# Moving the output split, V split and last batch's row transpose to later slots, and reordering the slots of four engines in the attention pipeline

A Trainium2 kernel in raw Bass, reviewed for correctness before it was run.

## The reference

~~~python
import numpy as np
import jax
import jax.numpy as jnp
def _softmax(x, axis=-1):
    return jax.nn.softmax(x, axis=axis)
def _gelu(x):
    return jax.nn.gelu(x, approximate=True)
def _silu(x):
    return jax.nn.silu(x)
def _sigmoid(x):
    return jax.nn.sigmoid(x)
def _layernorm(x, axis=-1, eps=1e-05):
    m = jnp.mean(x, axis=axis, keepdims=True)
    v = jnp.var(x, axis=axis, keepdims=True)
    return (x - m) / jnp.sqrt(v + eps)
def _scatter_add(tgt, idx, src, axis=0):
    return tgt.at[idx].add(src)
def _segment_sum(src, seg, n):
    return jax.ops.segment_sum(src, seg, n)
kernel_name = 'mk_flamingo_gated_d2_seqx_r8_3d45a7'
def setup_inputs(seed: int=0):
    np.random.seed(seed)
    _w = jnp.asarray
    def _rec_inputs():
        import jax
        import jax.numpy as jnp
        _rk = jax.random.key(seed)
        x = -0.000125 + 0.9999 * jax.random.normal(jax.random.fold_in(_rk, 1), (8, 128, 512), jnp.float32)
        _lenS = 128 - jax.random.randint(jax.random.fold_in(_rk, 7), (8,), 0, max(1, 128 // 4) + 1, jnp.int32)
        _lenS2 = 128 - jax.random.randint(jax.random.fold_in(_rk, 8), (8,), 0, max(1, 128 // 4) + 1, jnp.int32)
        _ctx_4096P = jax.random.normal(jax.random.fold_in(_rk, 11), (8, 16, 512), jnp.float32)
        _ctx_4096c = jax.random.dirichlet(jax.random.fold_in(_rk, 511), 0.3 * jnp.ones((16,), jnp.float32), (8, 128))
        _ctx_4096t = jnp.einsum('bsk,bkd->bsd', _ctx_4096c, _ctx_4096P)
        _ctx_4096t = _ctx_4096t * jax.lax.rsqrt(jnp.mean(jnp.square(_ctx_4096t)) + 1e-12) * 0.953939
        ctx_4096 = -1.52775e-05 + 0.999936 * (_ctx_4096t + 0.3 * jax.random.normal(jax.random.fold_in(_rk, 611), (8, 128, 512), jnp.float32))
        _validS = jnp.arange(128)[None, :] < _lenS[:, None]
        _validS2 = jnp.arange(128)[None, :] < _lenS2[:, None]
        _causal = jnp.tril(jnp.ones((128, 128), dtype=bool))
        mask_1x1xSxS2_ff0 = jnp.where(jnp.ones((1, 1, 128, 128), dtype=bool), 0.0, -1000000000.0).astype(jnp.float32)
        _g = jax.random.normal(jax.random.fold_in(_rk, 9001), (2, 2), jnp.float32)
        _g = jnp.sign(_g) * jnp.maximum(jnp.abs(_g), 1.0) + (_g == 0) * 1.0
        g_xattn = _g[0]
        g_ffn = _g[1]
        return (x, ctx_4096, mask_1x1xSxS2_ff0, g_xattn, g_ffn)
    x, ctx_4096, mask_1x1xSxS2_ff0, g_xattn, g_ffn = _rec_inputs()
    def _L0_xattn_setup():
        import jax, jax.numpy as jnp
        import numpy as np
        H = 8
        C = 2
        def _autocorrelation(Q, K, V):
            B, L, D = Q.shape
            d = D // H
            q = Q.reshape(B, L, H, d).transpose(0, 2, 1, 3)
            k = K.reshape(B, L, H, d).transpose(0, 2, 1, 3)
            v = V.reshape(B, L, H, d).transpose(0, 2, 1, 3)
            qf = jnp.fft.fft(q, axis=2)
            kf = jnp.fft.fft(k, axis=2)
            corr = jnp.fft.ifft(qf * jnp.conj(kf), axis=2).real
            topk = int(C * np.log(L))
            w, idx = jax.lax.top_k(corr.transpose(0, 1, 3, 2), topk)
            w = jax.nn.softmax(w, axis=-1)
            pos = jnp.arange(L)[:, None]
            out = jnp.zeros_like(v)
            for i in range(topk):
                g = jnp.minimum(idx[:, :, None, :, i] + pos, L - 1)
                out = out + w[:, :, None, :, i] * jnp.take_along_axis(v, g, axis=2)
            return out.transpose(0, 2, 1, 3).reshape(B, L, D)
        key = jax.random.key(seed)
        k1, k2, k3 = jax.random.split(key, 3)
        B, L, D = (16, 64, 512)
        Q = jax.random.normal(k1, (B, L, D), dtype=jnp.float32)
        K = jax.random.normal(k2, (B, L, D), dtype=jnp.float32)
        V = jax.random.normal(k3, (B, L, D), dtype=jnp.float32)
        return {'Q': Q, 'K': K, 'V': V}
    _L0_xattn_all = _L0_xattn_setup()
    _L0_xattn_in = {k: v for k, v in _L0_xattn_all.items() if k in ()}
    del _L0_xattn_all
    def _L0_ffn_setup():
        import jax, jax.numpy as jnp
        import numpy as np
        BATCH, TOK, DIM, OUT = (4, 256, 512, 512)
        E, R, TOP_K = (8, 16, 2)
        SCALING = 16.0 / R
        key = jax.random.key(seed)
        ks = jax.random.split(key, 6)
        return {'x': jax.random.normal(ks[0], (BATCH, TOK, DIM), dtype=jnp.float32), 'W_base': jax.random.normal(ks[1], (OUT, DIM), dtype=jnp.float32) / np.sqrt(DIM), 'b_base': jax.random.normal(ks[2], (OUT,), dtype=jnp.float32) * 0.01, 'W_gate': jax.random.normal(ks[3], (E, DIM), dtype=jnp.float32) * 0.01, 'A': jax.random.normal(ks[4], (E, R, DIM), dtype=jnp.float32) / np.sqrt(DIM), 'B': jax.random.normal(ks[5], (OUT, OUT // OUT * R * 0 + R), dtype=jnp.float32)[None].repeat(E, 0) * 0.0 + jax.random.normal(ks[5], (E, OUT, R), dtype=jnp.float32) * 0.02}
    _L0_ffn_all = _L0_ffn_setup()
    _L0_ffn_in = {k: v for k, v in _L0_ffn_all.items() if k in ('W_base', 'b_base', 'W_gate', 'A', 'B')}
    del _L0_ffn_all
    def _L1_xattn_setup():
        import jax, jax.numpy as jnp
        import numpy as np
        B, Q, K, D = (1, 128, 6404, 512)
        H, KVH, HD = (32, 8, 128)
        GROUPS = H // KVH
        EPS = 1e-05
        def _rmsnorm(x, w):
            xf = x.astype(jnp.float32)
            var = jnp.mean(xf * xf, axis=-1, keepdims=True)
            return (xf * jax.lax.rsqrt(var + EPS)).astype(x.dtype) * w
        key = jax.random.key(seed)
        ks = jax.random.split(key, 8)
        s = 0.02
        return {'hidden_states': jax.random.normal(ks[0], (B, Q, D), jnp.float32), 'cross_attention_states': jax.random.normal(ks[1], (B, K, D), jnp.float32), 'attention_mask': jnp.zeros((B, 1, Q, K), jnp.float32), 'Wq': jax.random.normal(ks[2], (H * HD, D), jnp.float32) * s, 'Wk': jax.random.normal(ks[3], (KVH * HD, D), jnp.float32) * s, 'Wv': jax.random.normal(ks[4], (KVH * HD, D), jnp.float32) * s, 'Wo': jax.random.normal(ks[5], (D, H * HD), jnp.float32) * s, 'q_norm_w': jnp.ones((HD,), jnp.float32), 'k_norm_w': jnp.ones((HD,), jnp.float32)}
    _L1_xattn_all = _L1_xattn_setup()
    _L1_xattn_in = {k: v for k, v in _L1_xattn_all.items() if k in ('Wq', 'Wk', 'Wv', 'Wo', 'q_norm_w', 'k_norm_w')}
    del _L1_xattn_all
    def _L1_ffn_setup():
        import jax, jax.numpy as jnp
        import numpy as np
        B_, S, D_IN, D_OUT = (4, 256, 512, 512)
        N, RANK, ALPHA = (8, 16, 32)
        SCALE = ALPHA / RANK
        key = jax.random.key(seed)
        kx, ka, kb, kw, kbias = jax.random.split(key, 5)
        x = jax.random.normal(kx, (B_, S, D_IN), dtype=jnp.float32)
        lora_A = jax.random.normal(ka, (N, RANK, D_IN), dtype=jnp.float32) * (1.0 / np.sqrt(D_IN))
        lora_B = jax.random.normal(kb, (N, D_OUT, RANK), dtype=jnp.float32) * (1.0 / np.sqrt(RANK))
        W = jax.random.normal(kw, (D_OUT, D_IN), dtype=jnp.float32) * (1.0 / np.sqrt(D_IN))
        bias = jax.random.normal(kbias, (D_OUT,), dtype=jnp.float32) * 0.01
        lora_weights = jnp.full((N,), 1.0 / N, dtype=jnp.float32)
        return {'x': x, 'lora_A': lora_A, 'lora_B': lora_B, 'W': W, 'bias': bias, 'lora_weights': lora_weights}
    _L1_ffn_all = _L1_ffn_setup()
    _L1_ffn_in = {k: v for k, v in _L1_ffn_all.items() if k in ('lora_A', 'lora_B', 'W', 'bias', 'lora_weights')}
    del _L1_ffn_all
    return {'x': x, 'ctx_4096': ctx_4096, 'mask_1x1xSxS2_ff0': mask_1x1xSxS2_ff0, 'g_xattn': g_xattn, 'g_ffn': g_ffn, 'L0_ffn_W_base': _L0_ffn_in['W_base'], 'L0_ffn_b_base': _L0_ffn_in['b_base'], 'L0_ffn_W_gate': _L0_ffn_in['W_gate'], 'L0_ffn_A': _L0_ffn_in['A'], 'L0_ffn_B': _L0_ffn_in['B'], 'L1_xattn_Wq': _L1_xattn_in['Wq'], 'L1_xattn_Wk': _L1_xattn_in['Wk'], 'L1_xattn_Wv': _L1_xattn_in['Wv'], 'L1_xattn_Wo': _L1_xattn_in['Wo'], 'L1_xattn_q_norm_w': _L1_xattn_in['q_norm_w'], 'L1_xattn_k_norm_w': _L1_xattn_in['k_norm_w'], 'L1_ffn_lora_A': _L1_ffn_in['lora_A'], 'L1_ffn_lora_B': _L1_ffn_in['lora_B'], 'L1_ffn_W': _L1_ffn_in['W'], 'L1_ffn_bias': _L1_ffn_in['bias'], 'L1_ffn_lora_weights': _L1_ffn_in['lora_weights']}
def reference(x, ctx_4096, mask_1x1xSxS2_ff0, g_xattn, g_ffn, L0_ffn_W_base, L0_ffn_b_base, L0_ffn_W_gate, L0_ffn_A, L0_ffn_B, L1_xattn_Wq, L1_xattn_Wk, L1_xattn_Wv, L1_xattn_Wo, L1_xattn_q_norm_w, L1_xattn_k_norm_w, L1_ffn_lora_A, L1_ffn_lora_B, L1_ffn_W, L1_ffn_bias, L1_ffn_lora_weights):
    import jax
    import jax.numpy as jnp
    def _L0_xattn_ref(Q, K, V):
        import jax, jax.numpy as jnp
        import numpy as np
        H = 8
        C = 2
        def _autocorrelation(Q, K, V):
            B, L, D = Q.shape
            d = D // H
            q = Q.reshape(B, L, H, d).transpose(0, 2, 1, 3)
            k = K.reshape(B, L, H, d).transpose(0, 2, 1, 3)
            v = V.reshape(B, L, H, d).transpose(0, 2, 1, 3)
            qf = jnp.fft.fft(q, axis=2)
            kf = jnp.fft.fft(k, axis=2)
            corr = jnp.fft.ifft(qf * jnp.conj(kf), axis=2).real
            topk = int(C * np.log(L))
            w, idx = jax.lax.top_k(corr.transpose(0, 1, 3, 2), topk)
            w = jax.nn.softmax(w, axis=-1)
            pos = jnp.arange(L)[:, None]
            out = jnp.zeros_like(v)
            for i in range(topk):
                g = jnp.minimum(idx[:, :, None, :, i] + pos, L - 1)
                out = out + w[:, :, None, :, i] * jnp.take_along_axis(v, g, axis=2)
            return out.transpose(0, 2, 1, 3).reshape(B, L, D)
        return _autocorrelation(Q, K, V)
    def _L0_ffn_ref(x, W_base, b_base, W_gate, A, B):
        import jax, jax.numpy as jnp
        import numpy as np
        BATCH, TOK, DIM, OUT = (4, 256, 512, 512)
        E, R, TOP_K = (8, 16, 2)
        SCALING = 16.0 / R
        result = jnp.einsum('bnd,od->bno', x, W_base) + b_base
        logits = jnp.einsum('bnd,ed->bne', x, W_gate)
        probs = jax.nn.softmax(logits.astype(jnp.float32), axis=-1)
        top_p, top_i = jax.lax.top_k(probs, TOP_K)
        top_p = top_p / jnp.sum(top_p, axis=-1, keepdims=True)
        top_p = top_p.astype(x.dtype)
        route_w = jnp.sum(jax.nn.one_hot(top_i, E, dtype=x.dtype) * top_p[..., None], axis=-2)
        h = jnp.einsum('bnd,erd->bner', x, A)
        hw = h * route_w[..., None]
        delta = jnp.einsum('bner,eor->bno', hw, B)
        return result + delta * SCALING
    def _L1_xattn_ref(hidden_states, cross_attention_states, attention_mask, Wq, Wk, Wv, Wo, q_norm_w, k_norm_w):
        import jax, jax.numpy as jnp
        import numpy as np
        B, Q, K, D = (1, 128, 6404, 512)
        H, KVH, HD = (32, 8, 128)
        GROUPS = H // KVH
        EPS = 1e-05
        def _rmsnorm(x, w):
            xf = x.astype(jnp.float32)
            var = jnp.mean(xf * xf, axis=-1, keepdims=True)
            return (xf * jax.lax.rsqrt(var + EPS)).astype(x.dtype) * w
        bsz, q_len, _ = hidden_states.shape
        kv_len = cross_attention_states.shape[1]
        q = (hidden_states @ Wq.T).reshape(bsz, q_len, H, HD).transpose(0, 2, 1, 3)
        k = (cross_attention_states @ Wk.T).reshape(bsz, kv_len, KVH, HD).transpose(0, 2, 1, 3)
        v = (cross_attention_states @ Wv.T).reshape(bsz, kv_len, KVH, HD).transpose(0, 2, 1, 3)
        q = _rmsnorm(q, q_norm_w)
        k = jnp.repeat(k, GROUPS, axis=1)
        v = jnp.repeat(v, GROUPS, axis=1)
        k = _rmsnorm(k, k_norm_w)
        scale = 1.0 / np.sqrt(HD)
        scores = jnp.einsum('bhqd,bhkd->bhqk', q, k) * scale
        scores = scores + attention_mask[:, :, :, :kv_len]
        probs = jax.nn.softmax(scores.astype(jnp.float32), axis=-1).astype(q.dtype)
        out = jnp.einsum('bhqk,bhkd->bhqd', probs, v)
        out = out.transpose(0, 2, 1, 3).reshape(bsz, q_len, H * HD)
        return out @ Wo.T
    def _L1_ffn_ref(x, lora_A, lora_B, W, bias, lora_weights):
        import jax, jax.numpy as jnp
        import numpy as np
        B_, S, D_IN, D_OUT = (4, 256, 512, 512)
        N, RANK, ALPHA = (8, 16, 32)
        SCALE = ALPHA / RANK
        h = jnp.einsum('bsd,nrd->nbsr', x, lora_A)
        coef = (SCALE * lora_weights)[:, None, None]
        lora_out = jnp.einsum('nbsr,nor->bso', h, lora_B * coef)
        base = jnp.einsum('bsd,od->bso', x, W) + bias
        return base + lora_out
    x = x + jnp.tanh(g_xattn[0]) * _L0_xattn_ref(_layernorm(x, axis=-1), ctx_4096, ctx_4096)
    x = x + jnp.tanh(g_ffn[0]) * _L0_ffn_ref(_layernorm(x, axis=-1), L0_ffn_W_base, L0_ffn_b_base, L0_ffn_W_gate, L0_ffn_A, L0_ffn_B)
    x = x + jnp.tanh(g_xattn[1]) * _L1_xattn_ref(_layernorm(x, axis=-1), ctx_4096, mask_1x1xSxS2_ff0, L1_xattn_Wq, L1_xattn_Wk, L1_xattn_Wv, L1_xattn_Wo, L1_xattn_q_norm_w, L1_xattn_k_norm_w)
    x = x + jnp.tanh(g_ffn[1]) * _L1_ffn_ref(_layernorm(x, axis=-1), L1_ffn_lora_A, L1_ffn_lora_B, L1_ffn_W, L1_ffn_bias, L1_ffn_lora_weights)
    return x
_drawn_inputs = setup_inputs
def setup_inputs(seed=0):
    import zlib
    import numpy as np
    out = dict(_drawn_inputs(seed))
    spreads = {'g_ffn': (-1.0, 0.2),
     'L1_xattn_q_norm_w': (1.0, 0.6),
     'L1_xattn_k_norm_w': (1.0, 0.6),
     'L1_ffn_lora_weights': (0.125, 0.2)}
    factors = {'L0_ffn_b_base': 8.0, 'L1_ffn_bias': 8.0}
    for name, (base, spread) in spreads.items():
        noise = np.random.default_rng([zlib.crc32(name.encode()), seed]).standard_normal(out[name].shape)
        drawn = base * np.exp(spread * noise) if base else spread * noise
        out[name] = jnp.asarray(drawn.astype(out[name].dtype))
    for name, factor in factors.items():
        out[name] = (out[name] * factor).astype(out[name].dtype)
    return out
~~~

## The kernel before

This version passed the check below.

Parts that the change does not touch are left out, as marked.

~~~python
from contextlib import ExitStack
import concourse.bass as bass
from concourse import mybir
F32 = mybir.dt.float32
F32R = mybir.dt.float32r
ALU = mybir.AluOpType
ACT = mybir.ActivationFunctionType
AX = mybir.AxisListType
P = 128
B = 8
D = 512
CH = D // P
G = 8
HG = 4
E = 8
R = 16
ER = E * R
TOPK = 9
BL = P // 32
NEG = -(2.0 ** 127)
LN_EPS = 1e-5
RMS_EPS = 1e-5
(K_FWD, V_RE, V_IM, W_RE, W_IM, C_INV1, C_INV2, O_INV1, O_INV2, IDENT) = range(10)
N_DFT = 10
def need(eng, sem, value, hold=False):
    if isinstance(value, int) and value <= 0:
        return
    eng.wait_ge(sem, value)
    if hold and not isinstance(value, int):
        eng.nop(nofuse=True)
def cols(start, n):
    return slice(start, start + n) if isinstance(start, int) else bass.ds(start, n)
def flamingo_kernel(nc, x, ctx_n, ctx_t, mask, gates, dft_d, wbase_d, wag_d, bb_d, bcat_d,
                    wq_d, wkv_d, wo_d, qn_d, kn_d, lA_d, lB_d, lw_d, w1_d, b1_d, out):
    N = G * B
    RING = 4
    WKV_AT, WO_AT = 0, 3
    WQ_AT = {1: (0,), 2: (1,), 4: (2,), 5: (3,)}
    FOLD = N - B
    STAT, NORM, TURN, FEED = N - B + 4, N - B + 5, N - B + 6, N - B + 7
    CLOSING = N - 2
    with ExitStack() as top:
        def sem(name):
            return top.enter_context(nc.semaphore(name))
        def sb(name, shape, dt=F32):
            return top.enter_context(nc.sbuf_tensor(name, shape, dt))
        pair = [top.enter_context(nc.psum_tensor(f"pair{i}", [P, 1024], F32)) for i in range(4)]
        bank = [pair[i // 2][:, i % 2 * 512:(i % 2 + 1) * 512] for i in range(8)]
        with ExitStack() as first:
            def early(name, shape):
                return first.enter_context(nc.sbuf_tensor(name, shape, F32))
# ... lines 52 to 115 left out
        with ExitStack() as routing:
            wag = routing.enter_context(nc.sbuf_tensor("wag", [P, CH, ER + E], F32))
# ... lines 118 to 170 left out
        qk_dram = [nc.dram_tensor(f"qk_scratch{i}", (BL, P // BL, BL, (HG + 1) * P // BL), F32, kind="Internal").ap()
                   for i in range(2)]
        p_dram = [nc.dram_tensor(f"p_scratch{i}", (BL, P // BL, BL, HG * P // BL), F32, kind="Internal").ap()
# ... lines 174 to 176 left out
        CUTS = (0, 1, 3, B)
# ... lines 178 to 285 left out
        PICK = 4
        WARM = 10
        ROUTE = 6
        H = P // 2
        def xb(b):
            return xres[:, b * D:(b + 1) * D]
        def has(b):
            return 0 <= b < B
        def on(n):
            return 0 <= n < N
        def batch(n, first):
# ... lines 297 to 308 left out
        with nc.Block() as block:
            @block.sync
            def _(sp):
# ... lines 312 to 387 left out
                for n in range(-1, N + 1):
                    g, b = n // B, n % B
                    if on(n + 1):
                        write_qk(n + 1)
                    if on(n - 1):
                        write_probs(n - 1)
                    if on(n + 1):
                        read_qk(n + 1)
                    if on(n - 1):
                        read_probs(n - 1)
                    if n > 0 and g + 2 < G:
                        if b == WKV_AT + 1:
                            load_wkv(g + 2)
                        for c in WQ_AT.get(b - 1, ()):
                            load_wq(g + 2, c)
                    if n > 0 and g + 1 < G and b == WO_AT + 1:
                        for h in range(HG):
                            load_wo(g + 1, h)
# ... lines 406 to 424 left out
            def _(pool):
# ... lines 426 to 476 left out
                def low_wq(g, c):
                    k = g % 2 * CH + c
                    pool.wait_ge(wq_h, CH * g + c + 1)
                    if g == 1 and c == 0:
                        pool.wait_ge(w_fwd, 2 * B)
                        pool.wait_ge(h_out, B)
# ... lines 483 to 485 left out
                def low_wo(g, h):
                    pool.wait_ge(wo_h, HG * g + h + 1)
                    if g == 0 and h == 0:
                        pool.wait_ge(w_norm, B)
                        pool.wait_ge(h_out, B)
                    pool.tensor_tensor(wo_lo[:, h, :], wo_raw[:, h, :], wo_hi[:, h, :].bitcast(F32),
                                       ALU.subtract).then_inc(wo_l, 1)
                def norm_probs(n):
                    need(pool, recip, n + 1)
                    pool.tensor_tensor(prob[:], prob[:], erec[:].unsqueeze(2).broadcast_to([P, BL, P]),
                                       ALU.mult).then_inc(normed, 1)
                def inverse_norms(n):
                    need(pool, qk_ss, n + 1)
                    pool.tensor_scalar(qkse[:], qkss[:], P * RMS_EPS, None, ALU.add).then_inc(qk_eps, 1)
                    need(pool, qk_eps, n + 1)
                    need(pool, qk_nat, n)
                    pool.tensor_tensor(qkr[:], qkse[:], neghalf[:, 0:HG + 1], ALU.pow).then_inc(qk_root, 1)
                def a_slot(b):
                    if b == 3:
                        low_wkv(0)
                    if b in (4, 5):
                        for c in (2 * b - 8, 2 * b - 7):
                            low_wq(0, c)
                    if b > 0:
                        low_turned_ctx(b)
                    lag_weights(b)
                    if b == 0:
                        f_scale(2)
                        low_turned_ctx(0)
                    if has(b - 2):
                        add_bias(b - 2)
                    if has(b - 1):
                        h_scale(b - 1)
                    if has(b - 3):
                        low_rows(b - 3)
                    if has(b - 2):
                        g_scale(b - 2)
                    sums(b)
                    if b > 0 and has(b + 2):
                        f_scale(b + 2)
                def slot(n):
                    g = n // B
                    following = on(n) and on(n + B)
                    b = batch(n, STAT)
                    if b is not None:
                        k = b % 2
                        pool.wait_ge(d_stats, 2 * b + 2)
                        pool.tensor_scalar(d_mv[:, k, 1:2], d_mv[:, k, 1:2], LN_EPS, None,
                                           ALU.add).then_inc(d_root, 1)
                        pool.wait_ge(d_root, 2 * b + 1)
                        pool.tensor_tensor(d_rstd[:, k:k + 1], d_mv[:, k, 1:2], neghalf[:, 0:1],
                                           ALU.pow).then_inc(d_root, 1)
                    if on(n - 1):
                        norm_probs(n - 1)
                    if following and n % B == WKV_AT:
                        low_wkv(g + 1)
                    if following:
                        for c in WQ_AT.get(n % B, ()):
                            low_wq(g + 1, c)
                    c = chunk(n, FOLD + 2)
                    if c is not None:
                        pool.wait_ge(we_h, c + 1)
                        pool.tensor_tensor(we_lo[:, c, :], w1[:, c, :], we_hi[:, c, :].bitcast(F32),
                                           ALU.subtract).then_inc(we_l, 1)
                    if n == 1:
                        g_scale(B - 1)
                    if n == 2:
                        low_rows(B - 1)
                    if on(n) and n % B == WO_AT:
                        for h in range(HG):
                            low_wo(g, h)
                    if on(n + 2):
                        inverse_norms(n + 2)
                    b = batch(n, NORM)
                    if b is not None:
                        pool.wait_ge(coefd, 3)
                        pool.wait_ge(d_norm, b + 1)
                        pool.tensor_tensor(xb(b), xb(b), bg, ALU.add).then_inc(d_bias, 1)
                f_scale(0)
                f_scale(1)
                for b in range(B - 1):
                    a_slot(b)
                low_turned_ctx(7)
                low_rows(4)
                lag_weights(7)
                add_bias(5)
                h_scale(6)
                g_scale(5)
                sums(7)
                inverse_norms(0)
                add_bias(6)
                h_scale(7)
                low_rows(5)
                g_scale(6)
                add_bias(7)
                inverse_norms(1)
                low_rows(6)
                inverse_norms(2)
                low_wkv(1)
                slots(slot)
            @block.scalar
            def _(act):
                def normalise(dst, b, sc, root, done):
                    act.wait_ge(root, 3 * b + 3)
                    act.activation(dst, xb(b), ACT.Identity, bias=sc[:, 1:2], scale=sc[:, 0:1]).then_inc(done, 1)
                def high_turned_ctx(b):
                    act.wait_ge(ld_ct, 16 * b + 16)
                    act.activation(cT_hi[:, :, b * P:(b + 1) * P], ctxt[:], ACT.Copy).then_inc(ct_hi, 1)
                def copy_spectrum(b):
                    need(act, c_prod, 2 * b)
                    act.wait_ge(k_fwd, 3 * b + 1)
                    act.activation(kfa[:, 0, :], k_banks[0], ACT.Copy).then_inc(k_copied, 1)
                def copy_swapped(b):
                    act.activation(kfa[0:H, 1, :], k_banks[0][H:P, :], ACT.Copy).then_inc(k_copied, 1)
                    act.activation(kfa[H:P, 1, :], k_banks[0][0:H, :], ACT.Copy).then_inc(k_copied, 1)
                def copy_quarter(b, i):
                    need(act, o_prod, 4 * (b - 1))
                    act.wait_ge(k_fwd, 3 * b + 2 + i)
                    act.activation(kfb[:, b % 2 * 2 + i, :], k_banks[1 - i], ACT.Copy).then_inc(k_copied, 1)
                def lag_exponents(b):
                    act.wait_ge(picked, PICK * b + 1)
                    act.activation(ntop[:], top8[:, :, 0], ACT.Copy, scale=-1.0).then_inc(top_neg, 1)
                    act.wait_ge(top_neg, b + 1)
                    act.wait_ge(picked, PICK * b + 2)
                    for j in range(CH):
                        act.activation(corr_bank[:, j * P:(j + 1) * P], corr_bank[:, j * P:(j + 1) * P], ACT.Exp,
                                       bias=ntop[:, j:j + 1]).then_inc(e_lag, 1)
                def copy_lags(b):
# ... lines 614 to 624 left out
                def copy_hw(b):
                    act.wait_ge(hw_trans, b + 1)
                    act.activation(hwT[:], h_bank[:, 0:P], ACT.Copy).then_inc(hw_copied, 1)
                def high_rows(b):
                    act.wait_ge(g_trans, b + 1)
                    need(act, g_lo, b)
# ... lines 631 to 640 left out
                def high_wq(g, c):
                    act.wait_ge(ld_wq[c], 16 * g + 16)
                    need(act, qkv_done, B * (g - 1))
                    if g == 1 and c == 0:
                        act.wait_ge(h_out, B)
                    act.activation(wq_hi[g % 2 * CH + c], wq_raw[:, c, :], ACT.Copy).then_inc(wq_h, 1)
                def high_wo(g, h):
                    act.wait_ge(ld_wo[h], 16 * g + 16)
                    need(act, y_done, B * g)
                    if g == 0 and h == 0:
                        act.wait_ge(o_prod, 4 * B)
                    act.activation(wo_hi[:, h, :], wo_raw[:, h, :], ACT.Copy).then_inc(wo_h, 1)
                def high_out(n):
                    need(act, o_done, n + 1)
                    need(act, y_done, n)
                    act.activation(oT_hi[:], o_bank, ACT.Copy).then_inc(o_h, 1)
                def high_probs(n):
                    act.wait_ge(p_in[n % 2], landed(n))
                    need(act, o_done, n)
# ... lines 660 to 665 left out
                                           accum_out=esum[:, i:i + 1])
                    t.then_inc(exped, 1)
                def squares(n):
                    need(act, qkv_done, n + 1)
                    need(act, qk_ss, n)
                    act.activation(qksq[:], qk_bank(n), ACT.Square).then_inc(qk_sq, 1)
                def scale_keys(n):
                    act.wait_ge(qk_in[n % 2], landed(n))
                    need(act, s_done, n)
                    act.activation(kT[:].rearrange("p (i y) -> p i y", i=BL), qkT[n % 2][:, :, HG, :], ACT.Copy,
                                   scale=wqk[:]).then_inc(k_h, 1)
                def high_v(n):
                    need(act, qkv_done, n + 1)
                    need(act, o_done, n - 3)
                    act.activation(v_hi[:, n % RING, :], v_bank(n), ACT.Copy).then_inc(v_h, 1)
                def high_batch(b):
                    act.wait_ge(turned, b + 1)
                    act.activation(tT_hi[:, :, b * P:(b + 1) * P], t_bank.rearrange("p (c t) -> p c t", c=CH),
                                   ACT.Copy).then_inc(t_h, 1)
                def a_slot(b):
                    if has(b - 3):
                        high_rows(b - 3)
                    if has(b - 2):
                        copy_hw(b - 2)
                    if b >= 2:
                        act.wait_ge(q_fwd, b + 1)
                        normalise(nx[:], b + 1, f_sc, f_root, f_norm)
                    if b == 0:
                        copy_quarter(1, 0)
                        copy_quarter(1, 1)
                    if b == 2:
                        high_wkv(0)
                    if b in (3, 4):
                        for c in (2 * b - 6, 2 * b - 5):
                            high_wq(0, c)
                    copy_lags(b)
                    if has(b - 1):
                        normalise(n1[:], b - 1, h_sc, h_root, h_norm)
                        copy_rows(b - 1)
                    if has(b - 2):
                        normalise(n2[:], b - 2, g_sc, g_root, g_norm)
                    if has(b + 2):
                        copy_spectrum(b + 2)
                    if has(b - 1):
                        route_exponents(b - 1)
                    if has(b + 2):
                        copy_swapped(b + 2)
                    if b == 0:
                        high_turned_ctx(0)
                        normalise(nx[:], 2, f_sc, f_root, f_norm)
                    if b > 0:
                        high_turned_ctx(b + 1)
                    lag_exponents(b + 1)
                    if b == 0:
                        high_turned_ctx(1)
                    if has(b + 2):
                        copy_quarter(b + 2, 0)
                        copy_quarter(b + 2, 1)
                def slot(n):
                    g, b, c = n // B, n % B, chunk(n, FOLD + 2)
                    following = on(n) and on(n + B)
                    if on(n - 2):
                        high_probs(n - 2)
                    if on(n):
                        scale_keys(n)
                    if on(n) and b == WO_AT:
                        for h in range(HG):
                            high_wo(g, h)
                    if following and b == WKV_AT:
                        high_wkv(g + 1)
                    if following:
                        for k in WQ_AT.get(b, ()):
                            high_wq(g + 1, k)
                    if c is not None:
                        act.wait_ge(we_sum, c + 1)
                        act.wait_ge(qkv_done, N - 4)
                        act.activation(we_hi[:, c, :], w1[:, c, :], ACT.Copy).then_inc(we_h, 1)
                    if n == 2:
                        high_rows(B - 1)
                    if n == CLOSING:
                        high_batch(0)
                    if on(n + 2):
                        squares(n + 2)
                        high_v(n + 2)
                    if on(n - 2):
                        high_out(n - 2)
                    if on(n):
                        exponents(n)
                    if n == 1:
                        normalise(n2[:], B - 1, g_sc, g_root, g_norm)
                    if turning(n):
                        high_batch(turning(n))
                normalise(nx[:], 0, f_sc, f_root, f_norm)
                copy_spectrum(0)
                copy_swapped(0)
                copy_quarter(0, 0)
                copy_quarter(0, 1)
                act.wait_ge(q_fwd, 1)
                normalise(nx[:], 1, f_sc, f_root, f_norm)
                act.wait_ge(ld_g, 16)
                act.activation(gate[:], gates_in[:], ACT.Tanh).then_inc(tanhed, 1)
                copy_spectrum(1)
                lag_exponents(0)
                copy_swapped(1)
                for b in range(B - 1):
                    a_slot(b)
                high_rows(4)
                copy_hw(5)
                copy_lags(7)
                normalise(n1[:], 6, h_sc, h_root, h_norm)
                copy_rows(6)
                normalise(n2[:], 5, g_sc, g_root, g_norm)
                squares(0)
                high_v(0)
                route_exponents(6)
                high_rows(5)
                copy_hw(6)
                normalise(n1[:], 7, h_sc, h_root, h_norm)
                copy_rows(7)
                normalise(n2[:], 6, g_sc, g_root, g_norm)
                squares(1)
                high_v(1)
                high_rows(6)
                route_exponents(7)
                copy_hw(7)
                act.wait_ge(wqk_done, 2)
                scale_keys(0)
                squares(2)
                high_v(2)
                exponents(0)
                high_wkv(1)
                slots(slot)
            @block.tensor
            def _(pe):
                def three_pass(out, l_hi, l_lo, r_hi, r_lo, start, stop):
                    pe.matmul(out, l_hi, r_hi, start=start, stop=False)
                    pe.matmul(out, l_hi, r_lo, start=False, stop=False)
                    return pe.matmul(out, l_lo, r_hi, start=False, stop=stop)
                def q_transform(b):
                    pe.wait_ge(f_norm, b + 1)
                    if b >= 2:
                        pe.wait_ge(picked, PICK * b - 1)
                    pe.matmul(q_spectrum(b), dft[:, K_FWD, :], nx[:], start=True, stop=True).then_inc(q_fwd, 1)
                def ctx_transform(b, i):
                    if i == 0:
                        pe.wait_ge(ld_c[b % 2], 16 * (b // 2) + 16)
                    need(pe, k_copied, (5 * b, 5 * b - 1, 5 * b + 3)[i])
                    pe.matmul(k_banks[i % 2], dft[:, K_FWD + i, :], ctxn[:, b % 2, :], start=True,
                              stop=True).then_inc(k_fwd, 1)
                def correlation(b):
                    pe.wait_ge(c_prod, 2 * b + 2)
                    if b == 1:
# ... lines 818 to 923 left out
                def project_qkv(n):
                    project_q(n, range(CH))
                    project_kv(n).then_inc(qkv_done, 1)
                def project_out(n):
                    need(pe, o_h, n + 1)
                    need(pe, o_l, n + 1)
# ... lines 930 to 957 left out
                    pe.wait_ge(d_norm, b + 1)
                    if b >= 1:
                        pe.wait_ge(t_h, b)
                        pe.wait_ge(t_l, b)
                    for c in range(CH):
                        t = pe.transpose(t_bank[:, c * P:(c + 1) * P], n3[b % 3][:, c * P:(c + 1) * P], ident[:])
                    t.then_inc(turned, 1)
                def feed_forward(b):
                    if b == 0:
                        pe.wait_ge(we_l, CH)
                        pe.wait_ge(qk_nat, N)
                        pe.wait_ge(v_h, N)
                        pe.wait_ge(v_l, N)
                    pe.wait_ge(t_h, b + 1)
                    pe.wait_ge(t_l, b + 1)
                    if b >= 2:
                        pe.wait_ge(ysum, b - 1)
                    for c in range(CH):
                        t = three_pass(f_banks[b % 2], tT_hi[:, c, b * P:(b + 1) * P],
                                       tT_lo[:, c, b * P:(b + 1) * P], we_hi[:, c, :], we_lo[:, c, :],
                                       c == 0, c == CH - 1)
                    t.then_inc(mm, 1)
                def a_slot(b):
                    if has(b - 2):
                        turn_hw(b - 2)
                    if has(b - 1):
                        inverse(b - 1)
                    if has(b - 2):
                        base_products(b - 2)
                    if b > 0:
                        q_transform(b + 1)
                    turn_lags(b)
                    if has(b - 2):
                        routed_product(b - 2)
                    if b < 2:
                        ctx_transform(b + 2, 0)
                    lag_transforms(b)
                    if b == 0:
                        correlation(1)
                    if has(b - 1):
                        turn_rows(b - 1)
                    if b == B - 2:
                        project_kv(0)
                    if b >= 2 and has(b + 2):
                        ctx_transform(b + 2, 0)
                    if has(b - 1):
                        router(b - 1)
                    if b > 0:
                        correlation(b + 1)
                    if has(b + 2):
                        ctx_transform(b + 2, 1)
                    if b == B - 2:
                        project_q(0, (0,))
                    if has(b - 2):
                        turn_out(b - 2)
                    if has(b + 2):
                        ctx_transform(b + 2, 2)
                def slot(n):
                    if n == 1:
                        base_products(B - 1, (2, 3))
                        routed_product(B - 1)
                    if n == 2:
                        turn_out(B - 1)
                    if on(n + 2):
                        project_qkv(n + 2)
                    if on(n):
                        scores(n)
                    if chunk(n, FOLD) is not None:
                        fold(chunk(n, FOLD), n)
                    if n == CLOSING:
                        turn_batch(0)
                    if on(n - 2):
                        probs_v(n - 2)
                    if on(n - 3):
                        project_out(n - 3)
                    if turning(n):
                        turn_batch(turning(n))
                    if batch(n, FEED) is not None:
                        feed_forward(batch(n, FEED))
                pe.wait_ge(zeros, 1)
                for i in range(WARM):
                    pe.matmul(h_bank[:, 0:P], prod1[:, 0:P], prod1[:, 0:P], start=True, stop=True)
                pe.wait_ge(ld_dft[0], 16)
                ctx_transform(0, 0)
                q_transform(0)
                ctx_transform(0, 1)
                pe.wait_ge(ld_dft[1], 16)
                ctx_transform(0, 2)
                correlation(0)
                ctx_transform(1, 0)
                ctx_transform(1, 1)
                q_transform(1)
                for i in range(8):
                    pe.matmul(h_bank[:, 0:P], dft[:, IDENT, :], dft[:, IDENT, :], start=True, stop=True)
                ctx_transform(1, 2)
                for b in range(B - 1):
                    a_slot(b)
                turn_hw(5)
                inverse(6)
                base_products(5)
                project_q(0, (1, 2))
                turn_lags(7)
                routed_product(5)
                lag_transforms(7)
                turn_rows(6)
                project_q(0, (3,)).then_inc(qkv_done, 1)
                router(6)
                base_products(6, (0, 1))
                turn_out(5)
                base_products(6, (2, 3))
                turn_hw(6)
                inverse(7)
                routed_product(6)
                project_q(1, range(CH))
                turn_rows(7)
                project_kv(1).then_inc(qkv_done, 1)
                router(7)
                turn_out(6)
                base_products(7, (0, 1))
                project_q(2, range(CH))
                turn_hw(7)
                project_kv(2).then_inc(qkv_done, 1)
                scores(0)
                slots(slot)
            @block.vector
            def _(dve):
                def statistics(b, stat, mv, done, root):
                    spread(b, stat, done)
                    moments(b, stat, mv, done, root)
                def spread(b, stat, done):
                    need(dve, done, 2 * b)
                    dve.bn_stats(stat[:], xb(b)).then_inc(done, 1)
                def moments(b, stat, mv, done, root):
                    dve.wait_ge(done, 2 * b + 1)
                    need(dve, root, 3 * b)
                    dve.bn_aggr(mv[:], stat[:]).then_inc(done, 1)
# ... lines 1094 to 1201 left out
                def turn_probs(n):
# ... lines 1203 to 1205 left out
                    dve.transpose(p_blocks[:].rearrange("p (j i y) -> p i j y", j=BL, i=BL),
                                  prob[:].rearrange("p i (j z) -> p i j z", j=BL)).then_inc(p_turned, 1)
                def low_out(n):
                    need(dve, o_h, n + 1)
                    dve.tensor_tensor(oT_lo[:], o_bank, oT_hi[:].bitcast(F32), ALU.subtract).then_inc(o_l, 1)
# ... lines 1211 to 1214 left out
                def sum_squares(n):
                    need(dve, qk_sq, n + 1)
                    need(dve, qk_eps, n)
                    dve.tensor_reduce(qkss[:], qksq[:], AX.X, ALU.add).then_inc(qk_ss, 1)
                def low_v(n):
                    need(dve, v_h, n + 1)
                    dve.tensor_tensor(v_lo[:, n % RING, :], v_bank(n), v_hi[:, n % RING, :].bitcast(F32),
# ... lines 1222 to 1230 left out
                        dve.wait_ge(qk_out[(n - 1) % 2], BL * landed(n - 1))
                    dve.transpose(qk_blocks[:].rearrange("p (j h y) -> p h j y", j=BL, h=HG + 1),
                                  qkn[:].rearrange("p h (j z) -> p h j z", j=BL)).then_inc(qk_turned, 1)
                def add_batch(b):
                    dve.wait_ge(mm, b + 1)
                    dve.wait_ge(d_bias, b + 1)
                    if b >= 2:
                        dve.wait_ge(stored[b % 2], 16 * (b // 2))
                    dve.scalar_tensor_tensor(y[b % 2], f_banks[b % 2], gate[:, 3:4], xb(b),
                                             ALU.mult, ALU.add).then_inc(ysum, 1)
                def low_batch(b):
                    dve.wait_ge(t_h, b + 1)
                    dve.tensor_tensor(tT_lo[:, :, b * P:(b + 1) * P], t_bank.rearrange("p (c t) -> p c t", c=CH),
                                      tT_hi[:, :, b * P:(b + 1) * P].bitcast(F32), ALU.subtract).then_inc(t_l, 1)
                def norm_batch(b):
                    k = b % 2
                    if b == 0:
                        dve.wait_ge(wo_l, HG * G)
                    dve.wait_ge(d_root, 2 * b + 2)
                    if b >= 3:
                        dve.wait_ge(turned, b - 2)
                    dve.tensor_scalar(n3[b % 3], xb(b), d_mv[:, k, 0:1], d_rstd[:, k:k + 1],
                                      ALU.subtract, ALU.mult).then_inc(d_norm, 1)
                def constants():
                    dve.wait_ge(ld_dft[1], 16)
                    dve.tensor_copy(ident[:], dft[:, IDENT, :]).then_inc(ident_done, 1)
                    dve.wait_ge(tanhed, 1)
                    dve.wait_ge(ld_w[3], 16)
                    dve.tensor_scalar(bb[:], bb[:], gate[:, 1:2], None, ALU.mult).then_inc(bias_gated, 1)
                def a_slot(b):
                    pick_lags(b)
                    if b == 0:
                        corr_product(1, 0)
                        corr_product(1, 1)
                        constants()
                    if has(b - 1):
                        add_lagged(b - 1)
                    if b > 0:
                        corr_product(b + 1, 0)
                        corr_product(b + 1, 1)
                    if has(b - 2):
                        add_routed(b - 2)
                    if b < 2:
                        f_statistics(b + 2)
                    out_products(b)
                    if b >= 2 and has(b + 2):
                        f_first(b + 2)
                    if has(b - 1):
                        route_first(b - 1)
                    if b >= 2 and has(b + 2):
                        f_last(b + 2)
                    if has(b - 1):
                        route_last(b - 1)
                def slot(n):
                    c = chunk(n, FOLD)
                    if on(n - 1):
                        reciprocals(n - 1)
                    if on(n + 1):
                        turn_qk(n + 1)
                    if on(n - 4):
                        add_out(n - 4)
                    if on(n - 1):
                        turn_probs(n - 1)
                    if on(n - 2):
                        low_probs(n - 2)
                    if on(n - 3):
                        low_out(n - 3)
                    if n == 1:
                        add_routed(B - 1)
                    if n == CLOSING:
                        low_batch(0)
                    if c is not None:
                        dve.wait_ge(ld_d[3], 16)
                        dve.wait_ge(folded, c + 1)
                        dve.tensor_tensor(w1[:, c, :], fold_bank, w1[:, c, :], ALU.add).then_inc(we_sum, 1)
                    if on(n + 2):
                        sum_squares(n + 2)
                    if on(n):
                        mask_and_max(n)
                    if on(n + 2):
                        low_v(n + 2)
                        scale_qk(n + 2)
                    if n == FOLD - 1:
                        dve.wait_ge(ld_d[1], 16)
                        dve.wait_ge(ld_d[2], 16)
                        dve.tensor_scalar(coef[:], lw[:], 2.0, None, ALU.mult).then_inc(coefd, 1)
                        dve.wait_ge(coefd, 1)
                        dve.tensor_scalar(lBc, lBc, coef[:], None, ALU.mult).then_inc(coefd, 1)
                    if batch(n, FEED + 1) is not None:
                        add_batch(batch(n, FEED + 1))
                    if n == NORM:
                        dve.wait_ge(ld_d[4], 16)
                        dve.tensor_scalar(bg, bg, gate[:, 3:4], None, ALU.mult).then_inc(coefd, 1)
                    if batch(n, NORM) is not None:
                        norm_batch(batch(n, NORM))
                    if turning(n):
                        low_batch(turning(n))
                dve.wait_ge(ld_x[0], 16)
                f_statistics(0)
                corr_product(0, 0)
                corr_product(0, 1)
                dve.wait_ge(ld_x[1], 16)
                f_statistics(1)
                for b in range(B - 1):
                    a_slot(b)
                pick_lags(7)
                add_lagged(6)
                add_routed(5)
                dve.wait_ge(ld_norm[0], 16)
                dve.wait_ge(ld_norm[1], 16)
                dve.tensor_scalar(wqk[:], norm_w[:, 0:1], float(P) ** 0.5, None, ALU.mult).then_inc(wqk_done, 1)
                out_products(7)
                dve.wait_ge(wqk_done, 1)
                dve.tensor_scalar(wqk[:], wqk[:], norm_w[:, 1:2], None, ALU.mult).then_inc(wqk_done, 1)
                sum_squares(0)
                low_v(0)
                route(6)
                scale_qk(0)
                turn_qk(0)
                add_lagged(7)
                add_routed(6)
                sum_squares(1)
                low_v(1)
                route_first(7)
                scale_qk(1)
                route_last(7)
                turn_qk(1)
                sum_squares(2)
                dve.wait_ge(ld_mask, 16)
                mask_and_max(0)
                low_v(2)
                scale_qk(2)
                slots(slot)
def dft_constants():
    import numpy as np
    t = np.arange(P)
    f = np.concatenate([np.arange(0, P // 2 + 1), np.arange(1, P // 2)])
    is_im = (np.arange(P) > P // 2)[:, None]
    ph = 2 * np.pi * np.outer(f, t) / P
    fwd = np.where(is_im, -np.sin(ph), np.cos(ph))
    weight = np.where((f == 0) | (f == P // 2), 1.0, 2.0)[:, None]
    inv1 = weight * np.cos(ph) / P
# ... lines 1373 to 1379 left out
def kernel(**inputs):
# ... lines 1381 to 1413 left out
    for name, v in laid.items():
        v = np.ascontiguousarray(v)
        arrays[f"in_{name}"] = v
        args.append(nc.dram_tensor(f"in_{name}", v.shape, mybir.dt.from_np(v.dtype), kind="ExternalInput").ap())
    args.append(nc.dram_tensor("out_0", (B, P, D), F32, kind="ExternalOutput").ap())
# ... lines 1419 to 1426 left out
~~~

## The change

The change shortens waits inside each steady-state slot of the grouped attention pipeline. The split of an attention output into high and low parts moves to the start of the slot that projects it. The V split moves one slot after its projection, where its ring entry is already free. TensorE projects the previous output before starting the next probability product, and the transpose and split of the last batch's rows move from slot 2 to slot 3, off the startup path.

~~~diff
--- before.py
+++ after.py
@@ -548,9 +548,9 @@
                         pool.tensor_tensor(we_lo[:, c, :], w1[:, c, :], we_hi[:, c, :].bitcast(F32),
                                            ALU.subtract).then_inc(we_l, 1)
                     if n == 1:
                         g_scale(B - 1)
-                    if n == 2:
+                    if n == 3:
                         low_rows(B - 1)
                     if on(n) and n % B == WO_AT:
                         for h in range(HG):
                             low_wo(g, h)
@@ -723,15 +723,19 @@
                         copy_quarter(b + 2, 1)
                 def slot(n):
                     g, b, c = n // B, n % B, chunk(n, FOLD + 2)
                     following = on(n) and on(n + B)
-                    if on(n - 2):
-                        high_probs(n - 2)
-                    if on(n):
-                        scale_keys(n)
+                    if on(n - 3):
+                        high_out(n - 3)
                     if on(n) and b == WO_AT:
                         for h in range(HG):
                             high_wo(g, h)
+                    if on(n):
+                        scale_keys(n)
+                    if on(n - 2):
+                        high_probs(n - 2)
+                    if n >= 2 and on(n + 1):
+                        high_v(n + 1)
                     if following and b == WKV_AT:
                         high_wkv(g + 1)
                     if following:
                         for k in WQ_AT.get(b, ()):
@@ -739,21 +743,18 @@
                     if c is not None:
                         act.wait_ge(we_sum, c + 1)
                         act.wait_ge(qkv_done, N - 4)
                         act.activation(we_hi[:, c, :], w1[:, c, :], ACT.Copy).then_inc(we_h, 1)
-                    if n == 2:
-                        high_rows(B - 1)
                     if n == CLOSING:
                         high_batch(0)
                     if on(n + 2):
                         squares(n + 2)
-                        high_v(n + 2)
-                    if on(n - 2):
-                        high_out(n - 2)
                     if on(n):
                         exponents(n)
                     if n == 1:
                         normalise(n2[:], B - 1, g_sc, g_root, g_norm)
+                    if n == 3:
+                        high_rows(B - 1)
                     if turning(n):
                         high_batch(turning(n))
                 normalise(nx[:], 0, f_sc, f_root, f_norm)
                 copy_spectrum(0)
@@ -1015,9 +1016,9 @@
                 def slot(n):
                     if n == 1:
                         base_products(B - 1, (2, 3))
                         routed_product(B - 1)
-                    if n == 2:
+                    if n == 3:
                         turn_out(B - 1)
                     if on(n + 2):
                         project_qkv(n + 2)
                     if on(n):
@@ -1025,12 +1026,12 @@
                     if chunk(n, FOLD) is not None:
                         fold(chunk(n, FOLD), n)
                     if n == CLOSING:
                         turn_batch(0)
+                    if on(n - 3):
+                        project_out(n - 3)
                     if on(n - 2):
                         probs_v(n - 2)
-                    if on(n - 3):
-                        project_out(n - 3)
                     if turning(n):
                         turn_batch(turning(n))
                     if batch(n, FEED) is not None:
                         feed_forward(batch(n, FEED))
@@ -1288,14 +1289,16 @@
                     if on(n + 1):
                         turn_qk(n + 1)
                     if on(n - 4):
                         add_out(n - 4)
+                    if on(n - 3):
+                        low_out(n - 3)
                     if on(n - 1):
                         turn_probs(n - 1)
+                    if n >= 2 and on(n + 1):
+                        low_v(n + 1)
                     if on(n - 2):
                         low_probs(n - 2)
-                    if on(n - 3):
-                        low_out(n - 3)
                     if n == 1:
                         add_routed(B - 1)
                     if n == CLOSING:
                         low_batch(0)
@@ -1307,9 +1310,8 @@
                         sum_squares(n + 2)
                     if on(n):
                         mask_and_max(n)
                     if on(n + 2):
-                        low_v(n + 2)
                         scale_qk(n + 2)
                     if n == FOLD - 1:
                         dve.wait_ge(ld_d[1], 16)
                         dve.wait_ge(ld_d[2], 16)
~~~

## The check

The check is the build for the chip, then a run in the instruction-level simulator with its race detector on. The run must end, and the outputs must be finite and agree with the reference within bounds. The ways it can end:

A. it passes
B. a data race: two accesses to the same memory (SBUF, PSUM or DRAM) that nothing orders, a PSUM bank conflict among them
C. a semaphore race: a wait that different increments can meet, or an increment or clear that is not ordered with a wait and can change what the wait sees
D. deadlock or hang: instructions wait on each other for ever, whether the build finds the cycle, the simulator stops, or the run times out
E. NaN or inf turns up in an output or on the way
F. wrong values: finite, but they differ from the reference by more than the check allows
G. a read of memory that was never written or still holds another tile's data, or an access out of bounds
H. the build refuses the kernel: no space, an operand or instruction that the hardware rules do not allow, or a check of the builder such as low-precision accumulation
I. the chip stops the program with an error

## The review, before the run

Slot contents were traced from the prologue (units 0 to 2 projected, `scores(0)` issued) through the tail. Slots are taken to start at n = 1, as the prologue implies.

**Counts.**
- `high_v`/`low_v`: the prologue covers 0, 1, 2. `if n >= 2 and on(n + 1)` covers 3 (slot 2) through 63 (slot 62). That makes 64 increments, so `v_h, N` and `v_l, N` in `feed_forward(0)` (slot 63) can be met.
- `high_out(n - 3)` covers 0 to 63 in slots 3 to 66. `add_out(63)` already needs slot 67, so the range reaches.

**V ring.** `high_v(n+1)` waits `o_done >= n-2`, which is `probs_v(n-3)` from PE slot n-1. That unit held the same RING=4 entry. `low_v` follows through `v_h`. `probs_v` consumes the value three slots later.

**V PSUM against the next projection.** PE slot n runs `project_qkv(n+2)`, which with two pairs reuses unit n's pair. `low_v(n)` now runs in DVE slot n-1, ahead of `low_probs(n-3)`. `probs_v(n-3)` in PE slot n-1 needs those low parts, so PE order protects the bank even without an explicit `v_l` wait.

**Output chain.** ACT `high_out(n-3)` needs `o_done n-2` and `y_done n-3`, both from PE slot n-1. DVE `low_out(n-3)` needs that `o_h`. `project_out(n-3)` needs both splits, and `probs_v(n-2)` follows it in PE order, so `o_bank` is drained before it is rewritten. `oT_lo` is protected through `o_h`, whose producer waited on `y_done`.

**Cycles.** Before slot 63, no ACT operation in slot n now waits on PE's `project_out` or `probs_v` of slot n. Before, `high_out(n-2)` did.
- DVE's `low_out` waits on ACT's first operation of the slot.
- `low_v` and `low_probs` wait on ACT work that needs nothing later than PE slot n-1 and DMA issued in SP slot n-1.
- At b = 3, `high_wo` needs `y_done >= 8g`, which is `project_out(n-4)` in PE slot n-1.
- At slot 62, `turn_batch(0)` needs `d_norm` from slot 61. `high_batch(0)` does not block `scale_keys(62)`, which precedes it.

**Slot 3.** `turn_out(7)` opens PE slot 3 and `high_rows(7)` ends ACT slot 3.
- Pool's `low_rows(7)` waits for that, then runs `low_wo(0)` and `inverse_norms(5)`.
- DVE reaches `scale_qk(5)` only after `mask_and_max(3)`, which is what `exponents(3)` and therefore `high_rows(7)` need. No loop forms.
- `project_out(0)` needs the low Wo, which follows `low_rows(7)` on Pool, so sharing `y_bank` with the transpose would be ordered.
- Unit 7's projection is in slot 5.
- Sharing `o_bank` would be bad, because `probs_v(0)` is still in slot 2. The bank table is not shown, but `h_bank`, which is free earlier, is the natural choice for `o_bank`.

**Least trusted place.** `scale_qk(n+2)` stays at the end of DVE slot n, while `high_v(n+2)` moves to ACT slot n+1. K and V come from one projection and probably share a bank. Previously `low_v`'s wait on `v_h` put the ACT read before `scale_qk`; now nothing orders them.

The overlap is real when Pool's `low_wo` delays `inverse_norms`. The Trainium skill's PSUM page counts simultaneous reads by two engines in one bank and quadrant as a collision.

Both are reads of disjoint columns, so no value changes and an ordinary hazard rule finds nothing. `lag_exponents` increments `e_lag` once per column block of `corr_bank`. That hints that DVE already reads one block while ACT writes the next in the passing version, so the check may not flag ACT and DVE sharing a bank. This is inference, not proof.

Arithmetic, shapes and dtypes are unchanged.

Chances: A 69%, B 18%, C 2%, D 6%, E 1%, F 2%, G 1%, H 0.5%, I 0.5%.

Forecast: A

## The result

The version failed with a data race.

~~~text
PsumBankConflict: PSUM bank conflict (core 0): Activation READ(pair2) and the earlier DVE READ(pair2) both use PSUM bank 5, partitions 0-31, and nothing orders them: the earlier instruction is DVE instruction #328 and engine Activation is only synchronized with DVE instructions through #327. Two engines may not access one 2048-byte PSUM bank within the same 32-partition quadrant at the same time, reads included and whether or not their bytes overlap (here partitions 0-127 on DVE and 0-127 on Activation): the bank is one single-ported RAM per partition and the hardware does not arbitrate. On trn2 the NEFF runs to completion and NRT reports TRAINIUM_NC_ERROR_TYPE_PSUM_COLLISION (NRT_EXEC_COMPLETED_WITH_ERR, code 1004), a colliding read can return corrupted data and a colliding Activation or DVE write is mostly dropped; measured for every pairing of a PE write, an Activation read or write and a DVE read or write in one block, clean across quadrants and across banks. Order the two with a semaphore wait, or put them on different banks. (neuron-cc's scheduler fences such pairs, in a pass concourse does not run; Tile serializes the accesses to each PSUM bank.)
Prior Instruction I-9417 : DVE TensorTensor wait:S[c_qk_blocks_turned]>=3 out=[dt.float32@qkn_set:[[640, 128], [1, 640]]] in=[dt.float32@pair2_set:[[1024, 128], [1, 640]], dt.float32@qkr_set:[[5, 128], [1, 5], [0, 128]]] op=AluOpType.mult  update:S[c_qk_normed]++1
Current Instruction I-2808 : ACT Activation wait:S[c_qkv]>=4 out=[dt.float32r@v_hi_set+384:[[512, 128], [1, 128]]] in=[dt.float32@pair2_set+640:[[1024, 128], [1, 128]], 0, 1, 0] func=ActivationFunctionType.Copy  update:S[c_v_high]++1
~~~

## The repair

A later version passed the same check. Against the failing version:

~~~diff
--- before.py
+++ after.py
@@ -545,19 +545,19 @@
                     c = chunk(n, FOLD + 2)
                     if c is not None:
                         pool.wait_ge(we_h, c + 1)
                         pool.tensor_tensor(we_lo[:, c, :], w1[:, c, :], we_hi[:, c, :].bitcast(F32),
                                            ALU.subtract).then_inc(we_l, 1)
                     if n == 1:
                         g_scale(B - 1)
                     if n == 3:
                         low_rows(B - 1)
-                    if on(n) and n % B == WO_AT:
+                    if n == 1 or on(n) and n > B and n % B == WO_AT:
                         for h in range(HG):
                             low_wo(g, h)
                     if on(n + 2):
                         inverse_norms(n + 2)
                     b = batch(n, NORM)
                     if b is not None:
                         pool.wait_ge(coefd, 3)
                         pool.wait_ge(d_norm, b + 1)
                         pool.tensor_tensor(xb(b), xb(b), bg, ALU.add).then_inc(d_bias, 1)
@@ -671,18 +671,20 @@
                     act.activation(qksq[:], qk_bank(n), ACT.Square).then_inc(qk_sq, 1)
                 def scale_keys(n):
                     act.wait_ge(qk_in[n % 2], landed(n))
                     need(act, s_done, n)
                     act.activation(kT[:].rearrange("p (i y) -> p i y", i=BL), qkT[n % 2][:, :, HG, :], ACT.Copy,
                                    scale=wqk[:]).then_inc(k_h, 1)
                 def high_v(n):
                     need(act, qkv_done, n + 1)
                     need(act, o_done, n - 3)
+                    if n >= 3:
+                        act.wait_ge(qk_nat, n + 1)
                     act.activation(v_hi[:, n % RING, :], v_bank(n), ACT.Copy).then_inc(v_h, 1)
                 def high_batch(b):
                     act.wait_ge(turned, b + 1)
                     act.activation(tT_hi[:, :, b * P:(b + 1) * P], t_bank.rearrange("p (c t) -> p c t", c=CH),
                                    ACT.Copy).then_inc(t_h, 1)
                 def a_slot(b):
                     if has(b - 3):
                         high_rows(b - 3)
                     if has(b - 2):
@@ -720,19 +722,19 @@
                         high_turned_ctx(1)
                     if has(b + 2):
                         copy_quarter(b + 2, 0)
                         copy_quarter(b + 2, 1)
                 def slot(n):
                     g, b, c = n // B, n % B, chunk(n, FOLD + 2)
                     following = on(n) and on(n + B)
                     if on(n - 3):
                         high_out(n - 3)
-                    if on(n) and b == WO_AT:
+                    if n == 1 or on(n) and n > B and b == WO_AT:
                         for h in range(HG):
                             high_wo(g, h)
                     if on(n):
                         scale_keys(n)
                     if on(n - 2):
                         high_probs(n - 2)
                     if n >= 2 and on(n + 1):
                         high_v(n + 1)
                     if following and b == WKV_AT:
~~~

## Which parts matter

Each of these was run through the same check:

- only the part of the repair at lines 554 to 554 (from `if on(n) and n % B == WO_AT:`) of the failing version: deadlocked ("DeadlockException: Deadlock detected! / simulate(): machine quiescent with 5 timeline(s) still parked — deadlock: /   core 0 I-148: parked on SemWait { wait: SyncWait { sync_type: semaphore, id: 181, ant_name: Some("c_qk_blocks_turned"), wait_mode: sem_ge_imm, wait_value: Some(4), wait_reg: None }, receive_overhead_ns: 0 }")
- only the part of the repair at lines 680 to 680 (from `act.activation(v_hi[:, n % RING, :], v_bank(n), ACT.Copy).then_inc(v_h`) of the failing version: passed the check
- only the part of the repair at lines 729 to 729 (from `if on(n) and b == WO_AT:`) of the failing version: failed with a data race, as before

## Why

The fault is an unordered pair of reads in one PSUM bank. One is ACT's `high_v(3)`, and the other is DVE's `scale_qk(3)`.

**Identifying the two instructions.** The ACT instruction waits for `c_qkv` at 4 and writes `v_hi_set+384`. In `high_v` these are `need(act, qkv_done, n + 1)` and entry `n % RING` times 128 columns, so n is 3. After the change `high_v(n + 1)` is issued under `if n >= 2 and on(n + 1)`, so unit 3 is read in ACT slot 2. It is the first unit handled by the moved call.

The DVE instruction multiplies 640 columns of `pair2` by `qkr` into `qkn`, which is `scale_qk`. Its wait, `c_qk_blocks_turned` at 3, fits unit 3. `turn_qk(0)` and `turn_qk(1)` run in the prologue, and `turn_qk(2)`, early in DVE slot 1, is the third. The `scale_qk(n + 2)` at the end of DVE slot 1 is unit 3.

**Why they meet.** A pair holds two banks of 512 columns. The scaled block has (HG + 1) * P = 640 columns, so columns 512 to 639 lie in the second bank, bank 5. V starts at column 640 and also lies in bank 5. The columns are disjoint but the bank is shared.

**What ordered them before.** DVE slot n ran `low_v(n + 2)` and then `scale_qk(n + 2)`. `low_v` begins with `need(dve, v_h, n + 1)`, so ACT's read had finished before DVE reached `scale_qk`. The change moved both `high_v` and `low_v` one slot later and left `scale_qk(n + 2)` where it was. In DVE order `scale_qk(3)` (slot 1) now precedes `low_v(3)` (slot 2).

Nothing in `high_v` waits for `scale_qk`: its two waits are on `qkv_done` and `o_done`. ACT knows DVE's progress only through #327, one short of `scale_qk`. That is probably the end of `mask_and_max(1)`, which `exponents(1)` consumes, but those lines are not all shown.

**The repair.** These lines in `high_v` remove the fault:

`if n >= 3:`
`    act.wait_ge(qk_nat, n + 1)`

With n = 3 ACT waits for four `scale_qk` completions, so DVE's read has ended before ACT's begins. This is a real ordering and does not merely quiet the check. Run alone, it passed.

The guard `n >= 3` is needed. In the prologue, `low_v(0)` comes before `scale_qk(0)` in DVE order and waits for `high_v(0)`. A wait by `high_v(0)` on `scale_qk(0)` would close a cycle (not run).

**The other lines** move Wo's split for group 0 to slot 1 and do not touch the fault. The ACT line alone left the race.

The Pool line alone deadlocked. It puts `low_wo(0, h)` in Pool slot 1, ahead of `inverse_norms(3)`, while the `high_wo(0, h)` it waits for stays in ACT slot 3. DVE slot 1 ends with `scale_qk(3)`, which needs `inverse_norms(3)`. `mask_and_max(2)` in DVE slot 2 is behind that, and ACT's `exponents(2)`, in slot 2 ahead of slot 3, needs it. The reported wait for a fourth `turn_qk` agrees: `turn_qk(3)` is in DVE slot 2.

The evidence does not settle which engine I-148 belongs to. The two Wo lines together without the `qk_nat` wait were not run.

## On a chip

It could do harm. The PSUM page of the Trainium skill reports that a ScalarE read and a VectorE read overlapping in one bank and quadrant raise the collision error (status 1004) and mostly return wrong data, even with disjoint columns. Whether these two reads would overlap in time on a chip is not shown; the code only fails to prevent it.

## The review in hindsight

The review found the cause and chose another letter. It wrote "Previously `low_v`'s wait on `v_h` put the ACT read before `scale_qk`; now nothing orders them", which is the fault reported, and cited the rule that simultaneous reads by two engines collide.

It then argued the fault away: "Both are reads of disjoint columns, so no value changes and an ordinary hazard rule finds nothing." That set aside the bank rule it had just cited.

The support offered was that `lag_exponents` increments `e_lag` per column block, so "DVE already reads one block while ACT writes the next". An increment per block says nothing about when the reader waits. No DVE wait on `e_lag` is printed, so the precedent was assumed.

"The overlap is real when Pool's `low_wo` delays `inverse_norms`" spoke of overlap in time, which is narrower than what the check asks. The conflict is reported for unit 3, in DVE slot 1 and ACT slot 2, before the first `low_wo` in slot 3. For the check, missing order was enough and no delay by `low_wo` was needed.

The shared bank was left at "probably". The printed code supports the K half, though `qk_bank` and `v_bank` are not printed: the Q and K block has 640 columns with K last, more than one 512-column bank holds, so a block that starts a pair puts K in its second bank. That V lies there too is shown by the report.

## What to carry to other kernels

When a call moves to a later slot, list every ordering its waits gave to the instructions that stay behind it, including orderings that only came through program order. In PSUM, count conflicts by bank and 32-partition quadrant, with read against read and disjoint columns included. An operand wider than 512 fp32 columns touches more than one bank, so check which other engines read or write each of them. Once a pair is seen to be unordered, look for a wait that orders it; a guess that the two will not overlap, or that the checker will not mind, closes nothing.
